# A change to a kernel

A Trainium2 kernel in Tile for eight cores. Each change is traced through the code before it is run; then its result is given, and at the end why.

## The inputs

From the reference program:

~~~python
kernel_name = 'mk_adj_resnorm_d2_adj_r2_7188f0'
_drawn_inputs = setup_float32
def setup_float32(seed: int=0):
    np.random.seed(seed)
    _w = jnp.asarray
    def _rec_inputs():
        import jax
        import jax.numpy as jnp
        _gk = jax.random.key(0)
        x = -0.0002037 + 1 * jax.random.normal(jax.random.fold_in(_gk, 1), (5000, 128), jnp.float32)
        _a = jax.random.bernoulli(jax.random.fold_in(_gk, 2), 0.0032, (5000, 5000))
        _a = jnp.logical_or(_a, jnp.swapaxes(_a, -1, -2))
        _a = jnp.logical_or(_a, jnp.eye(5000, dtype=bool))
        _af = _a.astype(jnp.float32)
        adj = _af
        return (x, adj)
    x, adj = _rec_inputs()
    def _L0_gnn_setup():
        import jax, jax.numpy as jnp
        import numpy as np
        N = 5000
        F = 128
        C = 16
        AL = 0.1
        EPS = 1e-12
        key = jax.random.key(0)
        k1, k2, k3, k4 = jax.random.split(key, 4)
        A = (jax.random.uniform(k1, (N, N)) > 0.99).astype(jnp.float32)
        x = jax.random.normal(k2, (N, F), dtype=jnp.float32)
        h0 = jax.random.normal(k3, (N, F), dtype=jnp.float32)
        labels = jax.random.randint(k4, (N,), 0, C)
        y = jax.nn.one_hot(labels, C, dtype=jnp.float32)
        return {'input': x, 'A': A, 'h0': h0, 'y': y}
    _L0_gnn_all = _L0_gnn_setup()
    _L0_gnn_in = {k: v for k, v in _L0_gnn_all.items() if k in ('h0', 'y')}
    del _L0_gnn_all
    def _L1_gnn_setup():
        import jax, jax.numpy as jnp
        import numpy as np
        N = 3072
        HID = 128
        T = 350
        DENSITY = 0.05
        key = jax.random.key(0)
        k1, k2, k3, k4, k5, k6 = jax.random.split(key, 6)
        h = jax.random.normal(k1, (N, HID), dtype=jnp.float32)
        a = jax.random.uniform(k2, (N, N), dtype=jnp.float32)
        mask = jax.random.uniform(k3, (N, N)) < DENSITY
        adj = jnp.where(mask, a, 0.0)
        simlar = jax.random.normal(k4, (N, N), dtype=jnp.float32)
        s = 1.0 / np.sqrt(HID)
        W_proj = jax.random.uniform(k5, (HID, HID), minval=-s, maxval=s, dtype=jnp.float32)
        b_proj = jnp.zeros((HID,), dtype=jnp.float32)
        W_gcn = jax.random.uniform(k6, (HID, HID), minval=-s, maxval=s, dtype=jnp.float32)
        b_gcn = jnp.zeros((HID,), dtype=jnp.float32)
        return {'h': h, 'adj': adj, 'simlar': simlar, 'W_proj': W_proj, 'b_proj': b_proj, 'W_gcn': W_gcn, 'b_gcn': b_gcn}
    _L1_gnn_all = _L1_gnn_setup()
    _L1_gnn_in = {k: v for k, v in _L1_gnn_all.items() if k in ('W_proj', 'b_proj', 'W_gcn', 'b_gcn')}
    del _L1_gnn_all
    return {'x': x, 'adj': adj, 'L0_gnn_h0': _L0_gnn_in['h0'], 'L0_gnn_y': _L0_gnn_in['y'], 'L1_gnn_W_proj': _L1_gnn_in['W_proj'], 'L1_gnn_b_proj': _L1_gnn_in['b_proj'], 'L1_gnn_W_gcn': _L1_gnn_in['W_gcn'], 'L1_gnn_b_gcn': _L1_gnn_in['b_gcn']}
def setup_float32(seed=0):
    import zlib
    import numpy as np
    out = dict(_drawn_inputs(seed))
    spreads = {'L1_gnn_b_proj': (0.0, 0.1), 'L1_gnn_b_gcn': (0.0, 0.1)}
    factors = {}
    for name, (base, spread) in spreads.items():
        noise = np.random.default_rng([zlib.crc32(name.encode()), seed]).standard_normal(out[name].shape)
        drawn = base * np.exp(spread * noise) if base else spread * noise
        out[name] = jnp.asarray(drawn.astype(out[name].dtype))
    for name, factor in factors.items():
        out[name] = (out[name] * factor).astype(out[name].dtype)
    return out
def setup_inputs():
    return {k: jnp.asarray(v).astype(jnp.bfloat16) for k, v in setup_float32(0).items()}
~~~

## The kernel

This version passes the check below.

~~~python
from contextlib import ExitStack
import numpy as np
from concourse import bass, mybir, tile
from concourse.kernels.custom_comms.mesh import tile_mesh_allgather_device
BF = mybir.dt.bfloat16
F16 = mybir.dt.float16
F32 = mybir.dt.float32
I32 = mybir.dt.int32
U16 = mybir.dt.uint16
Alu = mybir.AluOpType
Act = mybir.ActivationFunctionType
ET = mybir.EngineType
N = 5000
F = 128
C = 16
R = 8
S = 640
LAST = N - S
DUP = 7 * S - LAST
JB = 40
TOPK = 350.0
SCALE = 256.0
DIRECT = ()
GI = (256, 256, 128)
GS = ((0, 1), (2, 3), (4,))
CHUNKS = ((0, 0, 8), (0, 8, 8), (0, 16, 8), (0, 24, 16), (1, 0, 8), (1, 8, 8), (1, 16, 8), (1, 24, 16), (2, 0, 16), (2, 16, 24))
SP_LOADS = (
    (0, 0, 8), ("x", 0, 4), (0, 8, 8), ("x", 4, 4), (0, 16, 8), ("x", 8, 4), (0, 24, 11), ("x", 12, 4), (0, 35, 5), ("x", 16, 4),
    (1, 0, 8), ("x", 20, 4), (1, 8, 8), ("x", 24, 4), (1, 16, 8), ("x", 28, 4), (1, 24, 11), ("x", 32, 3), (1, 35, 5), ("x", 35, 5),
    (2, 0, 16), (2, 16, 19), (2, 35, 5))
UNITS = tuple((g, j, n) for g in range(2) for (j, n) in ((0, 8), (8, 8), (16, 8), (24, 8), (32, 8))) + (
    (2, 0, 16), (2, 16, 16), (2, 32, 8))
def input_shard_spec():
    return {}
ORDER = (
    -8, 0, 2, -2, 4, 6, 24, 8, -2, 10, 22, 12, 20, 18, 28, 16, -1, 14, 148, 32, 248, 152, 150, 272, 154, 252, 257, 156, 36, 251, -1, 158, 160, 262,
    40, 254, -1, 162, 164, 264, -1, 166, 168, 274, 44, 270, 288, 170, 48, 172, 298, 174, 176, 280, 283, 290, 266, 178, 180, 314, 278, 296, 52, 286,
    184, 300, 268, 276, 56, 182, 316, 324, 302, 305, 60, 284, 188, 340, 322, 64, 186, 292, 352, 116, 354, -1, 306, 190, 192, 368, 378, 68, 310, 196,
    370, 72, 294, 194, 124, 318, 363, 342, 308, 376, 198, 200, 326, 76, 348, 358, 312, 204, 394, 80, 320, 202, 356, 350, 396, 398, 206, 208, 420, 360,
    84, 402, 364, 212, 88, 406, 136, 400, 210, 330, 344, 592, 430, 422, 216, 132, 415, 424, 218, 413, 92, 140, 335, 426, 96, 380, 408, 214, 428, 432,
    346, 366, 100, 220, 410, 446, 224, 222, 104, 404, 328, 485, 448, 456, 226, 228, 389, 332, 372, 437, 418, 439, 374, 458, 108, 120, 450, 230, 384,
    454, 596, 472, 232, 452, 234, 598, 128, 476, 600, 112, 474, 336, 382, 482, 602, 480, 478, 338, 604, 236, 500, 682, 238, 240, 606, 502, 504, 564,
    242, 144, 608, 506, 526, 610, 390, 508, 386, 244, 612, 530, 246, 626, 614, 594, 440, 532, 628, 616, 528, 618, -1, 620, 434, 630, 416, 622, 534,
    624, -3, 632, 686, 258, 464, 552, 260, 698, 466, 634, 556, 580, 444, 636, 558, 554, 638, 584, 582, 442, 560, 460, 640, 588, 586, 566, 470, 642,
    736, 654, 644, 590, 656, 646, 658, 572, 724, 648, 660, 392, 570, 650, 662, 700, 664, 652, 666, 718, 575, 463, 712, 578, 690, 568, 668, 706, 538,
    670, 576, 742, 672, 512, 674, 772, 676, 562, 486, 468, 678, 730, 680, 536, 545, 694, 542, 510, 541, 517, 726, 515, 708, 491, 520, 548, 720, 495,
    738, 778, 519, 714, 522, 780, 492, 702, 728, 722, 716, 488, 704, 498, 710, 740, 786, 776, 774, 746, 546, 788, 496, 744, 734, 790, 732, 792, 794,
    782, 550, 752, 784, 748, 750, 796, 524, 758, 756, 798, 754, 770, 808, 768, 766, 810, 764, 812, 762, 814, 760, 816, 830, 832, 834, 802, 804, 836,
    818, 838, 820, 840, 842, 846, 848, 824, 826)
class Plan:
    def __init__(self):
        self.tasks = []
    def add(self, name, engines, fn, *rest, **kw):
        self.tasks.append((list(engines), fn))
    def run(self, idle):
        for o in ORDER:
            if o < 0:
                for _ in range(-o):
                    idle("PE")
            else:
                engines, fn = self.tasks[o // 2]
                fn(engines[o % 2])
def col0(jb):
    return 128 * jb if jb < 35 else LAST + 128 * (jb - 35)
def kernel(tc, ins, outs):
    nc = tc.nc
    out = outs[0]
    x, adj, h0, y = ins["x"], ins["adj"], ins["L0_gnn_h0"], ins["L0_gnn_y"]
    wp, bp, wg, bg = (ins["L1_gnn_W_proj"], ins["L1_gnn_b_proj"], ins["L1_gnn_W_gcn"], ins["L1_gnn_b_gcn"])
    groups = [list(range(8))]
    mask_np = np.zeros((128, 4), dtype=np.float32)
    for q in range(4):
        mask_np[32 * q:32 * q + 32, q] = 1.0
    cst = nc.inline_tensor(np.concatenate([np.eye(128, dtype=np.float32), mask_np], axis=1), name="cst")
    def start_of(eng):
        pid = eng.partition_id()
        return (pid * S - (pid // 7) * DUP).with_bounds(min_val=0, max_val=LAST)
    sb_cm = tc.sbuf_pool(name="sb", bufs=1)
    wk_cm = tc.sbuf_pool(name="wk", bufs=2)
    acc_cm = tc.psum_pool(name="pacc", bufs=1)
    h_cm = tc.psum_pool(name="ph", bufs=1)
    with sb_cm as sb, wk_cm as wk, acc_cm as pa, h_cm as ph, ExitStack() as stack:
        stack.enter_context(tc.manual_schedule())
        A, AC, Fm = {}, {}, {}
        for (g, j0, n) in CHUNKS:
            t = sb.tile([128, n, GI[g]], BF, name=f"a{g}_{j0}")
            for (gg, j, m) in UNITS:
                if gg == g and j0 <= j < j0 + n:
                    A[g, j] = t[:, j - j0:j - j0 + m, :]
            AC[g, j0] = t
        for (g, j0, n) in UNITS:
            Fm[g, j0] = sb.tile([128, n, GI[g]], BF, name=f"f{g}_{j0}")
        xl = sb.tile([128, 5, F], BF, name="xl")
        h0l = sb.tile([128, 5, F], BF, name="h0l")
        xh = sb.tile([128, 5, F], F32, name="xh")
        x1 = sb.tile([128, 5, F], BF, name="x1")
        wpt = sb.tile([128, F], BF, name="wpt")
        wgt = sb.tile([128, F], BF, name="wgt")
        bpt = sb.tile([128, 1], BF, name="bpt")
        bgt = sb.tile([1, F], BF, name="bgt")
        every = [sb.tile([128, R, n, F], BF, name=f"every{g}") for g, n in enumerate((2, 2, 1))]
        mine = [sb.tile([128, n, F], BF, name=f"mine{g}") for g, n in enumerate((2, 2, 1))]
        o_my = [sb.tile([128, n, F], BF, name=f"o_my{g}") for g, n in enumerate((2, 2, 1))]
        fall = sb.tile([128, R, 5], BF, name="fall")
        flag = sb.tile([1, 1], I32, name="flag")
        o_all = [sb.tile([128, R, n, F], BF, name=f"o_all{g}") for g, n in enumerate((2, 2, 1))]
        cstt = sb.tile([128, 132], F32, name="cstt")
        ident = sb.tile([128, 128], BF, name="ident")
        zer = sb.tile([128, 512], BF, name="zer")
        onec = sb.tile([128, 1], BF, name="onec")
        one16 = sb.tile([128, 1], F16, name="one16")
        oner = sb.tile([1, 128], BF, name="oner")
        mhalf = sb.tile([128, 2], F32, name="mhalf")
        bpf = sb.tile([128, 1], F32, name="bpf")
        accA = pa.tile([128, 4, F], F32, name="accA")
        accB = pa.tile([128, 512], F32, name="accB")
        zA = pa.tile([128, 4, F], F32, name="zA")
        hp = ph.tile([128, 2, 256], F32, name="hp")
        def acc(s):
            return accA[:, s, :] if s < 4 else accB[:, 0:128]
        pm = stack.enter_context(tc.psum_pool(name="pm", bufs=2))
        st = start_of(nc.sync)
        stp = start_of(nc.gpsimd)
        with tc.sbuf_pool(name="s0", bufs=1) as s0:
            ypad = s0.tile([128, JB, 32], BF, name="ypad")
            yloc = s0.tile([128, 5, C], BF, name="yloc")
            yrep = s0.tile([128, 5, 4, 32], BF, name="yrep")
            xs = s0.tile([128, JB, F], BF, name="xs")
            mv = s0.tile([128, 4, S], BF, name="mv")
            YT = [s0.tile([128, n, 128], BF, name=f"YT{n}") for n in (2, 8)]
            nc.scalar.dma_start(out=ypad[:, 0:8, 0:C], in_=y[0:1024, :].rearrange("(k p) c -> p k c", p=128))
            nc.scalar.dma_start(out=cstt[:], in_=cst[:, :])
            nc.scalar.dma_start(out=ypad[:, 35:40, 0:C], in_=y[LAST:N, :].rearrange("(k p) c -> p k c", p=128))
            nc.sync.dma_start(out=yloc[:], in_=y[bass.ds(st, S), :].rearrange("(k p) c -> p k c", p=128))
            nc.sync.dma_start(out=ypad[:, 8:35, 0:C], in_=y[1024:4480, :].rearrange("(k p) c -> p k c", p=128))
            def load_small(i, _):
                if i < 4:
                    dst, src = ((xl, x), (h0l, h0))[i // 2]
                    if i % 2:
                        nc.gpsimd.dma_start(out=dst[:, 4, :], in_=src[bass.ds(stp + 512, 128), :])
                    else:
                        nc.gpsimd.dma_start(out=dst[:, 0:4, :].rearrange("p (g e) f -> p g e f", e=2),
                                          in_=src[bass.ds(stp, 512), :].rearrange("(g p e) f -> p g e f", g=2, e=2))
                else:
                    dst, src = ((wpt, wp[:, :]), (wgt, wg[:, :]), (bpt, bp[:, None]), (bgt, bg[None, :]))[i - 4]
                    nc.gpsimd.dma_start(out=dst[:], in_=src)
            def load_a(g, a, n):
                j0 = max(j for (gg, j, m) in CHUNKS if gg == g and j <= a)
                nc.sync.dma_start_transpose(out=AC[g, j0][:, a - j0:a - j0 + n, :],
                                            in_=adj[bass.ds(st + 256 * g, GI[g]), col0(a):col0(a) + 128 * n])
            def load_x(a, n):
                nc.sync.dma_start(out=xs[:, a:a + n, :], in_=x[col0(a):col0(a) + 128 * n, :].rearrange("(k p) f -> p k f", p=128))
            nc.vector.memset(yrep[:, :, :, C:32], 0.0)
            nc.gpsimd.memset(ypad[:, :, C:32], 0.0)
            nc.vector.memset(zer[:], 0.0)
            nc.vector.memset(onec[:], 1.0)
            nc.vector.memset(oner[:], 1.0)
            nc.gpsimd.memset(one16[:], 1.0)
            nc.vector.memset(mhalf[:], -0.5)
            nc.tensor.matmul(accA[:], lhsT=zer[:, 0:128], rhs=zer[:], start=True, stop=True, skip_group_check=True)
            nc.tensor.matmul(accB[:], lhsT=zer[:, 0:128], rhs=zer[:], start=True, stop=True, skip_group_check=True)
            bt = {}
            pl = Plan()
            add = pl.add
            yT = s0.tile([128, S], BF, name="yT")
            def idle(e):
                nc.tensor.matmul(accB[:, 140:384], lhsT=zer[:, 0:128], rhs=zer[:, 0:244], start=False, stop=True, skip_group_check=True)
            def y_reps(e):
                for k in range(5):
                    nc.tensor.transpose(bt["mp"][:, 128 * k:128 * k + 128], yrep[:, k, :, :], ident[:])
            def y_blocks(e, h):
                if h == 0:
                    mp = pm.tile([128, 1024], F32, name="mt")[:].bitcast(BF)
                    bt["mp"], ytp = mp[:, 0:S], mp[:, 1024:1280]
                else:
                    ytp = hp[:].rearrange("p a b -> p (a b)").bitcast(BF)
                n = (2, 8)[h]
                bt["ytp", h] = ytp = ytp.rearrange("p (n c) -> p n c", n=n)
                for t in range(n):
                    nc.tensor.transpose(ytp[:, t, :], ypad[:, 4 * t + 8 * h:4 * t + 8 * h + 4, :], ident[:])
            def make_mv(q, eng):
                if eng == "DVE":
                    nc.vector.tensor_scalar(mv[:, q, :], yT[:], cstt[:, 128 + q:129 + q], None, Alu.mult)
                else:
                    nc.scalar.activation(mv[:, q, :], yT[:], Act.Copy, scale=cstt[:, 128 + q:129 + q])
            add("ident", {"DVE": .14}, lambda e: nc.vector.tensor_copy(ident[:], cstt[:, 0:128]), at=3.1, prio=-9)
            add("ytp0", {"PE": .1}, lambda e: y_blocks(e, 0), ["ident"], -9)
            add("YT0", {"ACT": .2}, lambda e: nc.scalar.copy(YT[0][:], bt["ytp", 0]), ["ytp0"], -9)
            add("yrep", {"DVE": .35}, lambda e: nc.vector.tensor_copy(yrep[:, :, :, 0:C], yloc[:].unsqueeze(2).to_broadcast([128, 5, 4, C])), at=3.8, prio=-9)
            add("mp", {"PE": .5}, y_reps, ["ytp0", "yrep"], -9)
            add("yT", {"DVE": .4}, lambda e: nc.vector.tensor_copy(yT[:], bt["mp"]), ["mp"], -9)
            add("ytp", {"PE": .8}, lambda e: y_blocks(e, 1), ["ident", "YT0"], -9, at=5.6)
            add("YT", {"ACT": .95}, lambda e: nc.scalar.copy(YT[1][:], bt["ytp", 1]), ["ytp"], -9)
            for q in range(4):
                add(("mv", q), {"DVE": .3, "ACT": .65}, lambda e, q=q: make_mv(q, e), ["yT"], -9)
            prev = None
            for li, (what, a, n) in enumerate(SP_LOADS):
                nxt = SP_LOADS[min(li + 1, len(SP_LOADS) - 1)][0]
                if what == "x":
                    c, fn, key = .182 * n, load_x, ("x", a)
                else:
                    c, fn, key = (.112 if what == 2 else .224) * n + (.105 if nxt == "x" else .36), (lambda j, m, g=what: load_a(g, j, m)), ("A", what, a)
                add(key, {"SP": c}, lambda e, fn=fn, a=a, n=n: fn(a, n), ([prev] if prev else []), lat=0.0, at=4.25)
                add(("got", key), {("dma", key): .95}, lambda e: None, [key], lat=0.0)
                prev = key
            for k in range(8):
                add(("s", k), {"Pool": .53}, lambda e, k=k: load_small(k, 1), ["ident"], -9, at=(18, 33, 20.5, 35, 23, 25.5, 28, 30.5)[k])
                add(("got", ("s", k)), {("dma", k): 5}, lambda e: None, [("s", k)], lat=0.0)
            def got_a(g, j0, n):
                return [("got", ("A", w, a)) for w, a, m in SP_LOADS if w == g and a < j0 + n and a + m > j0]
            def got_x(j0, n):
                return [("got", ("x", a)) for w, a, m in SP_LOADS if w == "x" and a < j0 + n and a + m > j0]
            def mm_m(i, o):
                g, j0, n = UNITS[i]
                gi = GI[g]
                mt = pm.tile([128, 1024], F32, name="mt")
                k = 512 // gi
                for c in range(0, 1024, 512):
                    jb = j0 + (1024 * o + c) // gi
                    if jb >= j0 + n:
                        break
                    u = jb // 4
                    nc.tensor.matmul(mt[:, c:c + 512], lhsT=YT[0][:, u, :] if u < 2 else YT[1][:, u - 2, :],
                                     rhs=mv[:, jb % 4:jb % 4 + k, 256 * g:256 * g + gi], start=True, stop=True)
                bt["m", i, o] = mt
            def evac(i, o, eng):
                if (i, "s") not in bt:
                    bt[i, "s"] = s0.tile([128, 2048], BF, name="ms", bufs=3)
                (nc.scalar.copy if eng == "ACT" else nc.gpsimd.tensor_copy)(bt[i, "s"][:, 1024 * o:1024 * o + 1024], bt["m", i, o][:])
            def zero_dup(i, eng):
                g, j0, n = UNITS[i]
                if j0 + n == JB:
                    (nc.gpsimd if eng == "Pool" else nc.vector).memset(A[g, j0][0:DUP, 35 - j0, :], 0.0)
            def mul(i):
                g, j0, n = UNITS[i]
                w = n * GI[g]
                b = s0.tile([128, 2048], BF, name="b", bufs=4)
                ab = s0.tile([128, 2048], BF, name="ab", bufs=2)
                nc.vector.tensor_tensor(b[:, 0:w], bt[i, "s"][:, 0:w], A[g, j0].rearrange("p j i -> p (j i)"), Alu.mult)
                bt[i, "b"] = (b, ab)
            def absb(i):
                w = UNITS[i][2] * GI[UNITS[i][0]]
                b, ab = bt[i, "b"]
                nc.vector.tensor_scalar(ab[:, 0:w].bitcast(U16), b[:, 0:w].bitcast(U16), 0x7FFF, None, Alu.bitwise_and)
            def bx(i, o):
                g, j0, n = UNITS[i]
                gi = GI[g]
                b = bt[i, "b"][0]
                for jj in range(n // 2 * o, n // 2 * o + n // 2):
                    jb = j0 + jj
                    for e, s in enumerate(GS[g]):
                        sl = slice(jj * gi + e, (jj + 1) * gi, len(GS[g]))
                        nc.tensor.matmul(acc(s), lhsT=b[:, sl], rhs=xs[:, jb, :], start=False, stop=(jb == JB - 1), skip_group_check=True)
            def rsum(i):
                g, j0, n = UNITS[i]
                gi = GI[g]
                ab = bt[i, "b"][1]
                for jj in range(n):
                    jb = j0 + jj
                    for e, s in enumerate(GS[g]):
                        sl = slice(jj * gi + e, (jj + 1) * gi, len(GS[g]))
                        nc.tensor.matmul(accB[:, 128 + s:129 + s], lhsT=ab[:, sl], rhs=onec[:], start=False, stop=(jb == JB - 1), skip_group_check=True)
            def relu(i):
                u = UNITS[i]
                nc.vector.tensor_scalar(Fm[u[0], u[1]][:], A[u[0], u[1]], 0.0, SCALE, Alu.max, Alu.mult)
            def quarter(i, h):
                u = UNITS[i]
                o = slice(u[2] // 4 * h, u[2] // 4 * h + u[2] // 4)
                return A[u[0], u[1]][:, o, :], Fm[u[0], u[1]][:, o, :]
            def sq(i, h, e):
                a, f = quarter(i, h)
                (nc.gpsimd if e == "Pool" else nc.vector).tensor_tensor(f, f, a, Alu.mult)
            def tanh(i, h):
                u = UNITS[i]
                f = Fm[u[0], u[1]]
                o = slice(u[2] // 2 * h, u[2] // 2 * h + u[2] // 2)
                nc.scalar.activation(f[:, o, :], f[:, o, :], Act.Tanh, scale=1.0 / SCALE)
            def count_mm(i):
                g, j0, n = UNITS[i]
                hv = Fm[g, j0].bitcast(F16)
                for jj in range(n):
                    for e, s in enumerate(GS[g]):
                        nc.tensor.matmul(accB[:, 133 + s:134 + s], lhsT=hv[:, jj, e::len(GS[g])], rhs=one16[:], start=False, stop=(j0 + jj == JB - 1), skip_group_check=True)
            def ln_bufs(n):
                return (wk.tile([128, n, 6], F32, name=f"bs{n}"), wk.tile([128, n, 2], F32, name=f"mv{n}"),
                        wk.tile([128, n], F32, name=f"ve{n}"), wk.tile([128, n], F32, name=f"rs{n}"))
            def ln_step(k, t, st_, n):
                bs, mv, ve, rs = st_
                if k == 0:
                    for e in range(n):
                        nc.vector.bn_stats(bs[:, e, :], t[:, e, :])
                elif k == 1:
                    for e in range(n):
                        nc.vector.bn_aggr(mv[:, e, :], bs[:, e, :])
                else:
                    nc.vector.tensor_scalar(ve[:], mv[:, :, 1], 1e-5, None, Alu.add)
            def add_ln(key, g, deps, prio):
                n = len(GS[g])
                prev = deps
                for k in range(3):
                    add((key, k), {"DVE": (.2 * n, .075 * n, .07)[k]}, lambda e, k=k: ln_step(k, bt[key][0], bt[key][1], n), prev, prio)
                    prev = [(key, k)]
                add((key, "pow"), {"Pool": .5 + .08 * n}, lambda e: ln_pow(bt[key][1], n), prev, prio)
            def ln_pow(st_, n):
                nc.gpsimd.tensor_tensor(st_[3][:], st_[2][:], mhalf[:, 0:n], Alu.pow)
            def ln_norm(t, n, dst, st, eng=None):
                _, mv, _, rs = st
                for e in range(n):
                    (nc.gpsimd if eng == "Pool" else nc.vector).tensor_scalar(dst(e), t[:, e, :], mv[:, e, 0:1], rs[:, e:e + 1], Alu.subtract, Alu.mult)
            def ln_pre(k, eng=None):
                if k == 2:
                    nc.vector.tensor_copy(bpf[:], bpt[:])
                else:
                    sl = (slice(0, 4), slice(4, 5))[k]
                    if eng == "Pool":
                        nc.gpsimd.tensor_scalar(xh[:, sl, :], h0l[:, sl, :], 0.1, None, Alu.mult)
                        nc.gpsimd.tensor_tensor(xh[:, sl, :], xh[:, sl, :], xl[:, sl, :], Alu.add)
                    else:
                        nc.vector.scalar_tensor_tensor(xh[:, sl, :], h0l[:, sl, :], 0.1, xl[:, sl, :], Alu.mult, Alu.add)
            def ln_a(g, k):
                n = len(GS[g])
                s_ = GS[g][0]
                if k == 0:
                    bt[g, "rr"] = wk.tile([128, n], F32, name=f"rr{n}")
                    nc.vector.tensor_scalar(bt[g, "rr"][:], accB[:, 128 + s_:128 + s_ + n], 1e-12, 1.0 / 0.9, Alu.max, Alu.mult)
                elif k == 1:
                    nc.vector.reciprocal(bt[g, "rr"][:], bt[g, "rr"][:])
                else:
                    t = wk.tile([128, n, F], F32, name=f"t{n}")
                    bt["ln", g] = (t, ln_bufs(n))
                    for e in range(n):
                        nc.vector.scalar_tensor_tensor(t[:, e, :], acc(s_ + e), bt[g, "rr"][:, e:e + 1], xh[:, s_ + e, :], Alu.mult, Alu.add)
            def ln_b(g):
                t, st_ = bt["ln", g]
                ln_norm(t, len(GS[g]), lambda e: x1[:, GS[g][e], :], st_)
            def h_t(g):
                tp = hp[:, 1, :].bitcast(BF)[:, 0:256].rearrange("p (n c) -> p n c", n=2)
                for e in range(len(GS[g])):
                    nc.tensor.transpose(tp[:, e, :], x1[:, GS[g][e], :], ident[:])
                bt[g, "tp"] = tp
            def h_c(g, eng):
                n, gi = len(GS[g]), GI[g]
                bt[g, "x1T"] = wk.tile([128, 256], BF, name="x1T")
                (nc.scalar.copy if eng == "ACT" else nc.vector.tensor_copy)(bt[g, "x1T"][:, 0:gi].rearrange("f (p e) -> f e p", e=n), bt[g, "tp"][:, 0:n, :])
            def h_p(g):
                bt[g, "hg"] = hp[:, 0, :]
                nc.tensor.matmul(bt[g, "hg"][:, 0:GI[g]], lhsT=wpt[:], rhs=bt[g, "x1T"][:, 0:GI[g]], start=True, stop=True)
            def h_n(g):
                bt[g, "h"] = wk.tile([128, 256], BF, name="h1T")
                nc.scalar.activation(bt[g, "h"][:, 0:GI[g]], bt[g, "hg"][:, 0:GI[g]], Act.Tanh, bias=bpf[:])
            def h_g(g):
                bt[g, "gp"] = gp = hp[:, 1, :].rearrange("p (n f) -> p n f", n=2)
                for e in range(len(GS[g])):
                    nc.tensor.matmul(gp[:, e, :], lhsT=bt[g, "h"][:, 128 * e:128 * e + 128], rhs=wgt[:], start=True, stop=True)
            def h_m(g, eng):
                n = len(GS[g])
                (nc.scalar.copy if eng == "ACT" else nc.vector.tensor_copy)(mine[g][:], bt[g, "gp"][:, 0:n, :])
            nu = len(UNITS)
            half = {i: (0, 1) if UNITS[i][2] * GI[UNITS[i][0]] == 2048 else (0,) for i in range(nu)}
            tiles = [(i, o) for i in range(nu) for o in half[i]]
            for n_, (i, o) in enumerate(tiles):
                g = UNITS[i][0]
                add(("m", i, o), {"PE": .45}, lambda e, i=i, o=o: mm_m(i, o),
                    ["YT0" if i == 0 else "YT"] + [("mv", q) for q in range(4)] + ([("ev", *tiles[n_ - 2])] if n_ > 1 else []) + ([("m", *tiles[n_ - 1])] if n_ else []), i - .5)
                if i not in DIRECT:
                    before = [k for k in range(i) if k not in DIRECT]
                    add(("ev", i, o), {"ACT": .91}, lambda e, i=i, o=o: evac(i, o, e),
                        [("m", i, o)] + ([("mul", before[-3])] if len(before) > 2 else []), i)
            for i in range(nu):
                g, j0, n = UNITS[i]
                w = n * GI[g] / 2048
                rd = got_a(g, j0, n)
                if j0 + n == JB:
                    add(("z", i), {"Pool": .2, "DVE": .14}, lambda e, i=i: zero_dup(i, e), got_a(g, j0, n), i - 2)
                    rd = [("z", i)]
                add(("relu", i), {"DVE": .07 + .53 * w}, lambda e, i=i: relu(i), rd, i - .7)
                for h in range(4):
                    add(("sq", i, h), {"Pool": .05 + 1.06 * w, "DVE": .07 + .27 * w}, lambda e, i=i, h=h: sq(i, h, e), [("cm", i)], i)
                for h in range(2):
                    add(("th", i, h), {"ACT": .1 + .85 * w}, lambda e, i=i, h=h: tanh(i, h), [("sq", i, 2 * h), ("sq", i, 2 * h + 1)], 20 + i)
                room = rd + ([("mul", i - 1)] if i else []) + ([("bx", i - 4, 1)] if i > 3 else []) + ([("rs", i - 2)] if i > 1 else [])
                if i in DIRECT:
                    for o in half[i]:
                        add(("ev", i, o), {"DVE": 1.14}, lambda e, i=i, o=o: mul_direct(i, o), [("m", i, o)] + room, i)
                    add(("mul", i), {"nil": 0.0}, lambda e: None, [("ev", i, half[i][-1])], lat=0.0)
                else:
                    add(("mul", i), {"DVE": .07 + 1.07 * w}, lambda e, i=i: mul(i), [("ev", i, half[i][-1])] + room, i)
                add(("abs", i), {"DVE": .07 + .53 * w}, lambda e, i=i: absb(i), [("mul", i)], i)
                for h in range(2):
                    add(("bx", i, h), {"PE": .5 * w}, lambda e, i=i, h=h: bx(i, h), [("mul", i)] + ([("bx", i, 0)] if h else []) + got_x(j0 + n // 2 * h, n // 2), i)
                add(("rs", i), {"PE": .4 * w}, lambda e, i=i: rsum(i), [("abs", i)], i + .1)
                add(("cm", i), {"PE": .4 * w}, lambda e, i=i: count_mm(i), [("relu", i)], i - .6)
            add(("lnp", 0), {"DVE": .6, "Pool": 2.66}, lambda e: ln_pre(0, e), [("got", ("s", 0)), ("got", ("s", 2))], 4.9)
            add(("lnp", 1), {"DVE": .2, "Pool": .98}, lambda e: ln_pre(1, e), [("got", ("s", 1)), ("got", ("s", 3))], 10)
            add(("lnp", 2), {"DVE": .07}, lambda e: ln_pre(2), [("got", ("s", 6))], 5)
            for g in range(3):
                n = len(GS[g])
                last = max(i for i in range(nu) if UNITS[i][0] == g)
                prev = [(k, i) + ((1,) if k == "bx" else ()) for i in range(nu) if UNITS[i][0] == g for k in ("bx", "rs")] + [("lnp", g // 2), ("lnp", 2)]
                pr = (8.4, -10, -10)[g]
                for k in range(3):
                    add(("lna", g, k), {"DVE": (.07, .08, .265 * n)[k]}, lambda e, g=g, k=k: ln_a(g, k), prev, pr)
                    prev = [("lna", g, k)]
                add_ln(("ln", g), g, prev, pr)
                add(("lnb", g), {"DVE": .26 * n}, lambda e, g=g: ln_b(g), [(("ln", g), "pow")], pr)
                chain = ("lnb", g)
                hold = [("hm", g - 1)] if g else [("got", ("s", 5))]
                for nm, eng, c, fn in (("ht", "PE", .15, h_t), ("hc", "DVE", .33, h_c), ("hp", "PE", .15, h_p), ("hn", "ACT", .36, h_n),
                                       ("hg", "PE", .15, h_g), ("hm", "DVE", .33, h_m)):
                    add((nm, g), {eng: c}, lambda e, fn=fn, g=g: fn(g, e) if fn in (h_c, h_m) else fn(g), [chain] + hold, pr)
                    chain, hold = (nm, g), []
            cc_box = []
            cc_stack = ExitStack()
            def open_cc(e):
                cc_box.append(cc_stack.enter_context(tc.collective(replica_groups=groups, sems=7, shared_outs=[t[:] for t in (*every, *o_all, fall)])))
            def gather(i, dst, src, pat="R p k f -> S p R k f"):
                cc = cc_box[0]
                inc = cc.remote_dma_broadcast_einops(dst, src, remote_sem=cc.sems[i], repeat=pat)
                cc.wait_inc(cc.sems[i], inc, acquire=[dst])
            def zs(s):
                return zA[:, s, :] if s < 4 else accB[:, 384:512]
            def z_init(again=False):
                for s in range(5):
                    nc.tensor.matmul(zs(s), lhsT=oner[:], rhs=bgt[:], start=(s == 0 or (again and s == 4)), stop=False, skip_group_check=True)
            def z_mm(i, piece):
                g, j0, n = UNITS[i]
                for jj in range(n):
                    r, l = (j0 + jj) // 5, (j0 + jj) % 5
                    if l // 2 == piece:
                        for e, s in enumerate(GS[g]):
                            nc.tensor.matmul(zs(s), lhsT=Fm[g, j0][:, jj, e::len(GS[g])], rhs=every[piece][:, r, l % 2, :],
                                             start=False, stop=False, skip_group_check=True)
            add("cc", {"Pool": 1.2}, open_cc, [("got", (("A",) + SP_LOADS[-1][:2]))], -5)
            add("Rdy", {"net": 3.0}, lambda e: None, ["cc"])
            for g in range(3):
                add(f"g{g}", {"Pool": .1}, lambda e, g=g: gather(g, every[g][:], mine[g][:]), ["cc", ("hm", g)], -5)
                add(f"G{g}", {"net": 2.6 if g == 2 else 3.3}, lambda e: None, [f"g{g}", "Rdy"])
            add("zi", {"PE": .3}, lambda e: z_init(), [("got", ("s", 7))], 0)
            for i in range(nu):
                w = UNITS[i][2] * len(GS[UNITS[i][0]]) * .067
                for p in range(3):
                    add(("z", i, p), {"PE": (.4, .4, .2)[p] * w}, lambda e, i=i, p=p: z_mm(i, p), ["zi", f"G{p}", ("th", i, 0), ("th", i, 1)], 200 + 20 * UNITS[i][0] + i)
            fgt = sb.tile([128, 5], BF, name="fgt")
            fs = sb.tile([1, 1], F32, name="fs")
            def flag_all(e):
                gather(6, fall[:], fgt[:], "R p k -> S p R k")
            def flag_mm(e):
                bt["fp"] = hp[0:1, 0, 0:5 * R]
                nc.tensor.matmul(bt["fp"], lhsT=onec[:], rhs=fall[:].rearrange("p r k -> p (r k)"), start=True, stop=True)
            def flag_sum(e):
                nc.vector.tensor_reduce(out=fs[:], in_=bt["fp"], op=Alu.add, axis=mybir.AxisListType.X)
                nc.vector.tensor_copy(flag[:], fs[:])
            def flag_my(e):
                nc.vector.tensor_scalar(fgt[:], accB[:, 133:138], TOPK, 0.5, Alu.is_le, Alu.is_lt)
            add("fgt", {"DVE": .1}, flag_my, [("cm", i) for i in range(nu)], -1)
            add("fall", {"Pool": .1}, flag_all, ["fgt"], -1, lat=3.0)
            add("fmm", {"PE": .1}, flag_mm, ["fall"] + [("hm", g) for g in range(3)], 350)
            add("fsum", {"DVE": .3}, flag_sum, ["fmm"], 400)
            o4 = out[0:7 * S, :].rearrange("(r i) f -> r i f", i=S)
            def fin_a(g):
                n, b = len(GS[g]), GS[g][0]
                t2 = wk.tile([128, n, F], F32, name=f"t{n}")
                zz = zA[:, b:b + n, :] if g < 2 else accB[:, 384:512].rearrange("p (e f) -> p e f", e=1)
                nc.vector.scalar_tensor_tensor(t2[:], zz, 0.0, x1[:, b:b + n, :], Alu.max, Alu.add)
                bt["fin", g] = (t2, ln_bufs(n))
            def fin_b(g):
                n, b = len(GS[g]), GS[g][0]
                t2, st_ = bt["fin", g]
                ln_norm(t2, n, lambda e: o_my[g][:, e, :], st_)
            def store(g, q, eng=None):
                n = len(GS[g])
                lo = DUP // 2 if g == 0 else 0
                if q == 0:
                    (eng or nc.sync).dma_start(out=o4[:, 256 * g:256 * g + GI[g], :].rearrange("r (p e) f -> p r e f", e=n), in_=o_all[g][:, 0:7, :, :])
                else:
                    (eng or nc.scalar).dma_start(out=out[LAST + 256 * g + lo * n:LAST + 256 * g + GI[g], :].rearrange("(p e) f -> p e f", e=n), in_=o_all[g][lo:, 7, :, :])
            for g in range(3):
                n = len(GS[g])
                us = [i for i in range(nu) if UNITS[i][0] == g]
                add(("fa", g), {"DVE": .07 + .14 * n}, lambda e, g=g: fin_a(g), [("lnb", g)] + ([("fa", g - 1)] if g else []) + [("z", i, p) for i in us for p in range(3)], -5)
                add_ln(("fin", g), g, [("fa", g)], -5)
                add(("fb", g), {"DVE": .26 * n}, lambda e, g=g: fin_b(g), [(("fin", g), "pow")], -5)
                add(("og", g), {"Pool": .1}, lambda e, g=g: gather(3 + g, o_all[g][:], o_my[g][:]), [("fb", g)], -5, lat=.4)
                add(("ogd", g), {"DMAT": .73 * n}, lambda e: None, [("og", g)], -5, lat=1.8)
                add(("st", g, 0), {"SP": .4}, lambda e, g=g: store(g, 0), [("ogd", g)], -5, lat=0.0)
                add(("st", g, 1), {"ACT": .4}, lambda e, g=g: store(g, 1), [("ogd", g)], -5, lat=0.0)
                add(("std", g), {"DMAT": 1.5}, lambda e: None, [("st", g, 0), ("st", g, 1)], -5, lat=0.0)
            pl.run(idle)
            cc_stack.close()
        with tc.sbuf_pool(name="tl", bufs=1) as tl:
            fb = nc.values_load(flag[0:1, 0:1], min_val=0, max_val=S * R)
            with tc.If(fb > 0, preferred_fallthrough_block=False):
                filt = tl.tile([128, JB * 128], F32, name="filt")
                work = tl.tile([128, JB * 128], F32, name="work")
                raw = tl.tile([128, JB * 128], BF, name="raw")
                fT = tl.tile([128, 128], BF, name="fT")
                mx = tl.tile([128, 8], F32, name="mx")
                z_init(True)
                for s in range(5):
                    g = min(s // 2, 2)
                    e, n = s - GS[g][0], len(GS[g])
                    src = adj[bass.ds(stp + 256 * g, GI[g]), :].rearrange("(p e) j -> p e j", e=n)
                    nc.gpsimd.dma_start(out=raw[:, 0:4480], in_=src[:, e, 0:4480])
                    nc.gpsimd.dma_start(out=raw[:, 4480:5120], in_=src[:, e, LAST:N])
                    nc.vector.memset(raw[:, 4480:4480 + DUP], 0.0)
                    nc.vector.tensor_scalar(work[:], raw[:], 0.0, None, Alu.max)
                    nc.vector.tensor_tensor(work[:], work[:], raw[:], Alu.mult)
                    nc.scalar.activation(filt[:], work[:], Act.Tanh)
                    nc.vector.tensor_copy(work[:], filt[:])
                    left = int(abs(TOPK)) if TOPK > 0 else 350
                    while left > 0:
                        nc.vector.max(out=mx[:], in_=work[:])
                        if left < 8:
                            nc.vector.memset(mx[:, left:8], -2.0)
                        nc.vector.match_replace(out=work[:], in_to_replace=mx[:], in_values=work[:], imm_value=-1.0)
                        left -= 8
                    nc.vector.tensor_scalar(work[:], work[:], 0.0, None, Alu.is_lt)
                    nc.vector.tensor_tensor(raw[:], work[:], filt[:], Alu.mult)
                    for jb in range(JB):
                        tp = hp[:, 1, :].bitcast(BF)[:, 0:128]
                        nc.tensor.transpose(tp, raw[:, 128 * jb:128 * jb + 128], ident[:])
                        nc.vector.tensor_copy(fT[:], tp)
                        r, l = jb // 5, jb % 5
                        nc.tensor.matmul(zs(s), lhsT=fT[:], rhs=every[l // 2][:, r, l % 2, :], start=False, stop=(jb == JB - 1), skip_group_check=True)
                for g in range(3):
                    fin_a(g)
                    for k in range(3):
                        ln_step(k, *bt["fin", g], len(GS[g]))
                    ln_pow(bt["fin", g][1], len(GS[g]))
                    fin_b(g)
                for g in range(3):
                    tile_mesh_allgather_device(tc, o_all[g][:], o_my[g][:], "R p k f -> S p R k f", replica_groups=groups)
                    for q in range(2):
                        store(g, q, nc.gpsimd)
~~~

## The check

Each version is built for the chip and then run in the instruction-level simulator with its race detector on. The run must end, and the outputs must be finite and agree with the reference within bounds. A version can fail by a data race, a semaphore race, a deadlock, NaN or inf, wrong values, a read of memory that it has not written, or a refusal by the build. The simulator fills memory that was never written with NaN and refuses most reads of bytes that still belong to an earlier tile. Tile gives a tile its slot at its first write; tiles of one tag take their slots in the order in which the code first writes them, while other ready work may be reordered; a deadlock over slots is found when the kernel is built. The race detector takes semaphore waits and drains, with what follows from them, as order. Queue order serves between TensorE's matmuls and transposes, except in the row-tile case below; on another engine it does not order a compute instruction's write after an earlier compute instruction's read, whatever the distance. It also counts as data races, when nothing orders them, two engines on one PSUM bank and 32-partition quadrant, reads included; two matmuls from different row tiles of one tiling mode into one bank and quadrant; and two Pool instructions in which different Q7 cores both read or both write the same 16 partitions, the cores being counted from each operand's start partition. A wait on an engine's compute instruction covers its earlier compute instructions. Most reads of SBUF or PSUM bytes last written under another tensor's name are refused, padding included.

## Change 1, to the kernel above

~~~diff
--- before.py
+++ after.py
@@ -33,20 +33,20 @@
 def input_shard_spec():
     return {}
 ORDER = (
-    -8, 0, 2, -2, 4, 6, 24, 8, -2, 10, 22, 12, 20, 18, 28, 16, -1, 14, 148, 32, 248, 152, 150, 272, 154, 252, 257, 156, 36, 251, -1, 158, 160, 262,
-    40, 254, -1, 162, 164, 264, -1, 166, 168, 274, 44, 270, 288, 170, 48, 172, 298, 174, 176, 280, 283, 290, 266, 178, 180, 314, 278, 296, 52, 286,
-    184, 300, 268, 276, 56, 182, 316, 324, 302, 305, 60, 284, 188, 340, 322, 64, 186, 292, 352, 116, 354, -1, 306, 190, 192, 368, 378, 68, 310, 196,
-    370, 72, 294, 194, 124, 318, 363, 342, 308, 376, 198, 200, 326, 76, 348, 358, 312, 204, 394, 80, 320, 202, 356, 350, 396, 398, 206, 208, 420, 360,
-    84, 402, 364, 212, 88, 406, 136, 400, 210, 330, 344, 592, 430, 422, 216, 132, 415, 424, 218, 413, 92, 140, 335, 426, 96, 380, 408, 214, 428, 432,
-    346, 366, 100, 220, 410, 446, 224, 222, 104, 404, 328, 485, 448, 456, 226, 228, 389, 332, 372, 437, 418, 439, 374, 458, 108, 120, 450, 230, 384,
-    454, 596, 472, 232, 452, 234, 598, 128, 476, 600, 112, 474, 336, 382, 482, 602, 480, 478, 338, 604, 236, 500, 682, 238, 240, 606, 502, 504, 564,
-    242, 144, 608, 506, 526, 610, 390, 508, 386, 244, 612, 530, 246, 626, 614, 594, 440, 532, 628, 616, 528, 618, -1, 620, 434, 630, 416, 622, 534,
-    624, -3, 632, 686, 258, 464, 552, 260, 698, 466, 634, 556, 580, 444, 636, 558, 554, 638, 584, 582, 442, 560, 460, 640, 588, 586, 566, 470, 642,
-    736, 654, 644, 590, 656, 646, 658, 572, 724, 648, 660, 392, 570, 650, 662, 700, 664, 652, 666, 718, 575, 463, 712, 578, 690, 568, 668, 706, 538,
-    670, 576, 742, 672, 512, 674, 772, 676, 562, 486, 468, 678, 730, 680, 536, 545, 694, 542, 510, 541, 517, 726, 515, 708, 491, 520, 548, 720, 495,
-    738, 778, 519, 714, 522, 780, 492, 702, 728, 722, 716, 488, 704, 498, 710, 740, 786, 776, 774, 746, 546, 788, 496, 744, 734, 790, 732, 792, 794,
-    782, 550, 752, 784, 748, 750, 796, 524, 758, 756, 798, 754, 770, 808, 768, 766, 810, 764, 812, 762, 814, 760, 816, 830, 832, 834, 802, 804, 836,
-    818, 838, 820, 840, 842, 846, 848, 824, 826)
+    -8, 24, 0, 2, -2, 4, 6, 8, 28, -5, 10, 17, 20, 18, 22, 32, 252, 152, 36, 154, 156, 276, 12, 158, 256, 259, 261, -3, 40, 14, 266, 254, 44, 160,
+    278, 162, 164, 268, 302, 48, 166, 281, 282, 168, 270, 52, 170, 292, 172, 284, 274, 174, 176, 286, 294, -1, 178, 180, 304, 56, 300, 318, 182, 184,
+    60, 328, 186, 188, 307, 312, 320, 272, 64, 190, 192, 330, 68, 326, 356, 344, 290, 120, 196, 308, 296, 288, 354, 346, 72, 322, 332, 372, 262, 352,
+    76, 298, 334, 194, 374, 324, 358, 198, 200, 336, 80, 384, 380, 202, 204, 84, 410, 136, 382, 206, 208, 361, 362, 398, 408, 314, 212, 88, 128, 348,
+    365, 210, 92, 140, 402, 436, 310, 434, 424, 214, 216, 460, 338, 368, 220, 400, 428, 426, 96, 340, 144, 406, 100, 393, 432, 390, 419, 316, 404,
+    413, 462, 350, 104, 386, 218, 430, 450, 486, 108, 222, 388, 224, 452, 376, 342, 488, 596, 378, 148, 228, 112, 476, 124, 454, 230, 366, 456, 600,
+    478, 396, 458, 480, 602, 504, 132, 370, 484, 116, 416, 482, 604, 226, 506, 508, 606, 510, 264, 568, 512, 686, 608, 232, 630, 610, 632, 612, 234,
+    236, 634, 614, 702, 570, 414, 238, 616, 240, 636, 618, 242, 244, 620, 530, 599, 622, 594, 246, 248, 578, 638, 532, 534, 250, 466, 556, 536, 624,
+    394, 626, 538, 628, 560, 640, 584, 690, 422, 642, 562, 558, 464, 588, 420, 644, 564, 586, 590, 470, 646, 577, 592, 648, 582, 658, 650, 660, -1,
+    440, 652, 662, 472, 664, 654, 728, 666, 668, 656, 722, 670, 573, 716, 575, 694, 442, 672, 580, 710, 469, 674, 704, 676, 444, 490, 678, 776, 680,
+    734, 542, 474, 682, 514, 684, 566, 493, 698, 448, 740, 499, 546, 495, 724, 545, 500, 718, 549, 438, 730, 516, 712, 552, 706, 496, 446, 720, 726,
+    732, 714, 550, 708, 502, 780, 738, 790, 540, 792, 742, 554, 782, 744, 794, 784, 756, 796, 521, 754, 798, 523, 748, 750, 800, 746, 519, 736, 802,
+    525, 752, 526, 758, 786, 528, 762, 788, 760, 774, 812, 778, 768, 814, 766, 764, 816, 818, 770, 820, 806, 808, 772, 822, 834, 824, 836, 838, 840,
+    842, 844, 846, 828, 830, 850, 852)
 class Plan:
     def __init__(self):
         self.tasks = []
@@ -132,7 +132,6 @@
             nc.scalar.dma_start(out=cstt[:], in_=cst[:, :])
             nc.scalar.dma_start(out=ypad[:, 35:40, 0:C], in_=y[LAST:N, :].rearrange("(k p) c -> p k c", p=128))
             nc.sync.dma_start(out=yloc[:], in_=y[bass.ds(st, S), :].rearrange("(k p) c -> p k c", p=128))
-            nc.sync.dma_start(out=ypad[:, 8:35, 0:C], in_=y[1024:4480, :].rearrange("(k p) c -> p k c", p=128))
             def load_small(i, _):
                 if i < 4:
                     dst, src = ((xl, x), (h0l, h0))[i // 2]
@@ -148,6 +147,8 @@
                 j0 = max(j for (gg, j, m) in CHUNKS if gg == g and j <= a)
                 nc.sync.dma_start_transpose(out=AC[g, j0][:, a - j0:a - j0 + n, :],
                                             in_=adj[bass.ds(st + 256 * g, GI[g]), col0(a):col0(a) + 128 * n])
+            def load_y(e):
+                nc.sync.dma_start(out=ypad[:, 8:35, 0:C], in_=y[1024:4480, :].rearrange("(k p) c -> p k c", p=128))
             def load_x(a, n):
                 nc.sync.dma_start(out=xs[:, a:a + n, :], in_=x[col0(a):col0(a) + 128 * n, :].rearrange("(k p) f -> p k f", p=128))
             nc.vector.memset(yrep[:, :, :, C:32], 0.0)
@@ -189,7 +190,7 @@
             add("yrep", {"DVE": .35}, lambda e: nc.vector.tensor_copy(yrep[:, :, :, 0:C], yloc[:].unsqueeze(2).to_broadcast([128, 5, 4, C])), at=3.8, prio=-9)
             add("mp", {"PE": .5}, y_reps, ["ytp0", "yrep"], -9)
             add("yT", {"DVE": .4}, lambda e: nc.vector.tensor_copy(yT[:], bt["mp"]), ["mp"], -9)
-            add("ytp", {"PE": .8}, lambda e: y_blocks(e, 1), ["ident", "YT0"], -9, at=5.6)
+            add("ytp", {"PE": .8}, lambda e: y_blocks(e, 1), ["ident", "YT0", ("got", "yr")], -9)
             add("YT", {"ACT": .95}, lambda e: nc.scalar.copy(YT[1][:], bt["ytp", 1]), ["ytp"], -9)
             for q in range(4):
                 add(("mv", q), {"DVE": .3, "ACT": .65}, lambda e, q=q: make_mv(q, e), ["yT"], -9)
@@ -200,9 +201,13 @@
                     c, fn, key = .182 * n, load_x, ("x", a)
                 else:
                     c, fn, key = (.112 if what == 2 else .224) * n + (.105 if nxt == "x" else .36), (lambda j, m, g=what: load_a(g, j, m)), ("A", what, a)
-                add(key, {"SP": c}, lambda e, fn=fn, a=a, n=n: fn(a, n), ([prev] if prev else []), lat=0.0, at=4.25)
+                add(key, {"SP": c}, lambda e, fn=fn, a=a, n=n: fn(a, n), ([prev] if prev else []), lat=0.0, at=2.85)
                 add(("got", key), {("dma", key): .95}, lambda e: None, [key], lat=0.0)
                 prev = key
+                if li == 0:
+                    add("yr", {"SP": 1.55}, load_y, [key], lat=0.0)
+                    add(("got", "yr"), {("dma", "yr"): .95}, lambda e: None, ["yr"], lat=0.0)
+                    prev = "yr"
             for k in range(8):
                 add(("s", k), {"Pool": .53}, lambda e, k=k: load_small(k, 1), ["ident"], -9, at=(18, 33, 20.5, 35, 23, 25.5, 28, 30.5)[k])
                 add(("got", ("s", k)), {("dma", k): 5}, lambda e: None, [("s", k)], lat=0.0)
~~~

### Trace

1. Hunks, in the diff's order.
 - `ORDER` is replaced whole. It fixes the call sequence of every task, since `self.tasks[o // 2]` is called with `engines[o % 2]`.
 - The up-front DMA into `ypad[:, 8:35, 0:C]` on the sync queue is removed.
 - `load_y` is added. It is the same DMA with the same bytes, now as a function.
 - "ytp" gains the dependency `("got", "yr")`. `Plan.add` discards dependencies, so only `ORDER` matters.
 - In the `SP_LOADS` loop, after `li == 0`, two tasks "yr" and `("got", "yr")` are added. Every later index moves by 2 and every later `ORDER` code by 4. The `at` value is discarded.
 No pool, shape or PSUM tile changes.

2. Task numbers in the new version.
 - 0 to 11 run from ident to the four mv. 12 is A(0,0), 13 its got, 14 yr, 15 its got, and 16 is x0.
 - `SP_LOADS` has 23 entries (13 of A and 10 of x), so 46 + 2 tasks fill 12..59.
 - The small loads are 60..75.
 - `UNITS` has 13 entries. Twelve have width 2048 and two halves, the last has one, so there are 25 tiles. Tile t has m at 76+2t and ev at 77+2t, which fills 76..125.
 - A unit has 13 tasks (relu, 4 sq, 2 th, mul, abs, 2 bx, rs, cm), and 14 with a leading z where j0+n = 40. Unit 0 is 126..138, 1 from 139, 2 from 152, 3 from 165, 4 is 178..191, 5 from 192, 6 from 205, 7 from 218, 8 is 231..243, 9 is 244..257, 10 from 258, 11 from 271, 12 is 284..297.
 - lnp is 298..300 and the tail ends with st(2,1) = 426, code 852. The last entry of `ORDER` is 852, so the numbering closes.

3. The moved load: is `ypad[:, 8:35, 0:C]` written before its first reader? `ORDER` begins `-8, 24, 0, 2, -2, 4, 6, 8, 28`. Code 28 is task 14, `load_y`. "ytp" is code 12, well after it. The earlier code 2 (`y_blocks(e, 0)`) reads `ypad[:, 4 * t:...]` for t = 0, 1, so blocks 0..7, which the scalar queue loads. The padding `ypad[:, :, C:32]` is memset before either. The load itself touches only columns 0..15, disjoint from the memset. This closes.

4. Does a plain DMA behind a transpose on SP matter? Code 24 is a transpose on `nc.sync`, and every transpose in the kernel stays on that queue. The Trainium skill's DMA page warns of two transposing streams in flight and says that a transpose next to ordinary DMAs needs nothing. Closed.

5. YT and early matmuls. m(0,0) (152) and m(0,1) (156) come before "ytp" and use jb 0..7, so u is 0 or 1 and `YT[0]` is read. YT (14) comes before m(1,0) (160), the first reader of `YT[1]`. The mv tasks (17, 20, 18, 22) all come before 152. The tag "mt" has two buffers: mp, then m(0,0), then m(0,1), and the last reuses the slot of mp, whose readers YT0 (4) and yT (10) are past. Closed.

6. First units. relu0 (252) follows A(0,0). cm0 (276) follows relu0, and the sq calls 256, 259, 261, 254 follow cm0, so the count sees the unsquared values. Both ev(0,·) (154, 158) come before mul0 (266). bx(0,0) (270) needs x0 and bx(0,1) (272) needs x4 (40); both are loaded earlier. Unit 1: 162 and 166 before 292. Unit 2: 170 and 174 before 318. All hold.

7. Middle units. Unit 3: ev 178, 182 before mul 344. Unit 4: 186, 190 and z4 (356) before mul 372. Unit 5: 194, 198 before 398. Unit 6: 202, 206 before 424. Unit 7: 210, 214 before 450. Unit 8: 218, 222 before 476.
 The tag "ab" with two buffers: abs5 (400) comes after rs3 (352), abs6 (426) after rs4 (380), abs7 (452) after rs5 (406), abs8 (478) after rs6 (432). The tag "b" with four: mul7 (450) follows bx(3,1) (350), and mul8 (476) follows bx(4,1) (378). These close.

8. Unit 9. Its tiles are 18 and 19, so m(9,0) is 224, ev(9,0) is 226, m(9,1) is 228 and ev(9,1) is 230. mul9 is task 244+8 = 252 (z, relu, 4 sq, 2 th before it), code 504. The list reads `224, 452, 376, 342, 488, 596, 378, 148, 228, 112, 476, 124, 454, 230, 366, 456, 600, 478, 396, 458, 480, 602, 504, 132, 370, 484, 116, 416, 482, 604, 226, 506`. Code 230 comes first, then 504, and 226 only after that. No other 226 occurs in the list.

9. Is the early mul harmless? `mul` reads `bt[i, "s"][:, 0:w]` with w = 8 × 256 = 2048, so both halves. At 504 the only call that has written this tile is `evac(9, 1)`, which creates it and writes `[1024:2048]`. Columns 0..1023 are written by `evac(9, 0)`, called later in program order. Tile derives dependencies from program order, so mul9 waits for 230 only, and 226 is held behind mul9 as a write after a read.

10. What lies in those bytes? The tag "ms" has `bufs=3`, so unit 9's tile takes a slot that an earlier unit's tile held (unit 6 by rotation). Its first half was last written under that tile's name. The check refuses most reads of bytes that still belong to an earlier tile. The cause can be seen in the plan: mul's dependency is `("ev", i, half[i][-1])`, only the last half, and nothing requires ev(9,0) before ev(9,1). The list used a freedom the dependencies left open.

11. Could a deadlock or a build refusal come sooner? mul9 needs ev(9,1), which needs m(9,1). m(9,1) takes the slot of m(8,1), released by ev(8,1) (222). ev(9,0) waits on mul9, and m(10,0) (232) comes after ev(9,0). No cycle. The operands of `tensor_tensor` keep their shapes, so no rule is broken at build.

12. Remaining places, briefly. lnp0 (596) follows s0 (120) and s2 (128). lnp2 (600) follows s6 (144). lnp1 is 599, on Pool, after s1 (124) and s3 (132). z9 (488) follows A(1,35) (100). The tail 846, 828, 830, 850, 852 keeps the last gather before its stores. No earlier fault appears.

13. Weighing: moving the y load is sound. The new `ORDER` calls mul9 before ev(9,0), so on every schedule the multiply reads half of an "ms" tile that this tile never wrote. The forecast is a refused read of another tile's bytes. Had the read been let through, stale products would give wrong values, but the refusal comes first.

Verdict before the run: it reads memory that it has not written, or goes out of bounds (chance of passing: 3 in 100).

### Result

The version read memory that it had not written, or went out of bounds.

~~~text
concourse.bass_interp.WorkerFailure: Worker process crashed during simulation: 1 (exit code 1), 2 (exit code 1), 3 (exit code 1), 4 (exit code 1), 5 (exit code 1), 6 (exit code 1), 7 (exit code 1), 8 (exit code 1)
Worker 1 raised RuntimeError: Attempt to read data for sbuf tensor ms_815 (id: 96) accessed memory that's potentially conflicting with
- ms_551 (line 233, id: 85)
(The other workers' errors are in this exception's `raised`, and on stderr.)
~~~

## Trying a fix

Steps 8 to 10 found this fault: `ms_815` is likely unit 9's "ms" tile, and `ms_551` likely unit 6's, whose bytes remain in the unwritten half. The repair must call `evac(9, 0)`, code 226, before mul9, code 504; after 224 and before 228 suits the "mt" rotation.

~~~diff
--- before.py
+++ after.py
@@ -39,6 +39,6 @@
     76, 298, 334, 194, 374, 324, 358, 198, 200, 336, 80, 384, 380, 202, 204, 84, 410, 136, 382, 206, 208, 361, 362, 398, 408, 314, 212, 88, 128, 348,
     365, 210, 92, 140, 402, 436, 310, 434, 424, 214, 216, 460, 338, 368, 220, 400, 428, 426, 96, 340, 144, 406, 100, 393, 432, 390, 419, 316, 404,
-    413, 462, 350, 104, 386, 218, 430, 450, 486, 108, 222, 388, 224, 452, 376, 342, 488, 596, 378, 148, 228, 112, 476, 124, 454, 230, 366, 456, 600,
-    478, 396, 458, 480, 602, 504, 132, 370, 484, 116, 416, 482, 604, 226, 506, 508, 606, 510, 264, 568, 512, 686, 608, 232, 630, 610, 632, 612, 234,
+    413, 462, 350, 104, 386, 218, 430, 450, 486, 108, 222, 388, 224, 452, 376, 342, 488, 596, 378, 148, 226, 228, 112, 476, 124, 454, 230, 366, 456, 600,
+    478, 396, 458, 480, 602, 504, 132, 370, 484, 116, 416, 482, 604, 506, 508, 606, 510, 264, 568, 512, 686, 608, 232, 630, 610, 632, 612, 234,
     236, 634, 614, 702, 570, 414, 238, 616, 240, 636, 618, 242, 244, 620, 530, 599, 622, 594, 246, 248, 578, 638, 532, 534, 250, 466, 556, 536, 624,
     394, 626, 538, 628, 560, 640, 584, 690, 422, 642, 562, 558, 464, 588, 420, 644, 564, 586, 590, 470, 646, 577, 592, 648, 582, 658, 650, 660, -1,
~~~

Both halves of unit 9's "ms" tile are then written before `mul(9)` reads them. Code 226 still follows m(9,0), 224, and mul6, 424, whose slot the tile takes by rotation, and it precedes m(10,0), 232. Every code still occurs once. Units 10 to 12 have both or their only evacuation before their mul, and the later z, gather and store codes keep their order. The remaining risk is a second ordering slip in the long list that the refusal hid. Chance of passing: 90 in 100.

The patched version passed the check.

The run confirms that code 226, called before 228, removes the refusal and that no further fault shows in the check; the patched version was not run on a chip. This cures the fault and gives up nothing of the change: the moved y load and the rest of the new `ORDER` stay. Unit 6 as the earlier owner stays likely, not proven. The entry for `mul` could also name `("ev", i, 0)`, though `Plan.add` ignores it.

## Why change 1 failed

The rule is the check's: most reads of bytes that still belong to an earlier tile are refused, this multiply's among them. Nothing forced both evacuations to come first, since `Plan.add` keeps no dependency. The first kernel, four codes lower, calls 222 and 226 before 500, which protected it.

A chip would be harmed: the code makes it multiply adjacency blocks 32 to 35 of group 1 by stale products, and the later `evac(9, 0)` is never used. Not run on one.

The trace in hindsight. The forecast was right, and steps 8 to 10 decided it. Two slips change nothing: step 2 ends the tail at st(2,1), though the empty task `("std", 2)`, 427, follows it and has no code in `ORDER`; and step 9's "waits for 230 only" holds among the evacuations, since the multiply also waits for its A blocks. The recount agrees: 25 tiles fill tasks 76 to 125, `mul` of unit 9 is 244 + 8 = 252, and the last code 852 is st(2,1). Every other unit has its evacuations before its multiply, and the pass of the patched version, which moves one code only, bears out that this was the fault. The result settles the kind of refusal and that both tiles are of the "ms" tag. Unit 6 as earlier owner, in step 10, rests on rotation. Step 11's absence of a cycle over slots is borne out, since such a deadlock would have been found at the build, and the simulation started.

To carry over. When a hand-written call order is replaced, renumber the tasks and check, for each tile filled by several calls, that every filling call precedes the first full read; a dependency on the last piece alone does not ensure that.
